# A change to a kernel

A Trainium2 kernel in raw Bass. Each change is traced through the code before it is run; then its result is given, and at the end why.

## The inputs

From the reference program:

~~~python
kernel_name = 'mk_macaron_d1_jaxref_r4_7463c1'
~~~

The reference program's inputs, by name, type and shape:

~~~text
L0_attn_x: float32 [4, 1024, 256]
L0_attn_Wq: float32 [256, 256]
L0_attn_bq: float32 [256]
L0_attn_Wk: float32 [256, 256]
L0_attn_bk: float32 [256]
L0_attn_Wv: float32 [256, 256]
L0_attn_bv: float32 [256]
L0_attn_Wo: float32 [256, 256]
L0_attn_bo: float32 [256]
L0_attn_J_attn: float32 [16, 16, 16]
L0_attn_lambda_attn: float32 []
L0_ffn_Wg: float32 [256, 8]
L0_ffn_W_in: float32 [8, 256, 1024]
L0_ffn_W_out: float32 [8, 512, 256]
~~~

## The kernel

This version passes the check below. Parts that the changes do not touch are left out, as marked.

~~~python
from contextlib import ExitStack
import concourse.bass as bass
from concourse import mybir
F32 = mybir.dt.float32
F32R = mybir.dt.float32r
BF16 = mybir.dt.bfloat16
I32 = mybir.dt.int32
ALU = mybir.AluOpType
ACT = mybir.ActivationFunctionType
AX = mybir.AxisListType
P = 128
BATCH, SEQ, D = 4, 1024, 256
TOK = BATCH * SEQ
NT = TOK // P
KD = D // P
EXP, TOPK, FF = 8, 2, 512
CAP = 1280
ST = CAP // P
KF = FF // P
NK = TOPK * NT
SLOTS = EXP * ST
NOWHERE = 1 << 20
LN_EPS = 1e-5
CHUNKS = [(0, 512), (512, 512), (1024, 256)]
class Kit:
# ... lines 26 to 33 left out
    def part(self, eng):
        eng.sem_inc(self.step_sem("parted"), 1)
    def sb(self, name, shape, dt=F32, ctx=None):
        return (ctx or self.ctx).enter_context(self.nc.sbuf_tensor(name, shape, dt))
# ... lines 38 to 44 left out
        for sems in self.kept.values():
            for sem in sems:
                eng.sem_clear(sem)
    def sem(self, name):
        return self.ctx.enter_context(self.nc.semaphore(name))
    def sems(self, prefix, names):
        return [self.sem(f"{prefix}_{n}") for n in names.split()]
def chain(kit, eng, sem):
    def link(ins):
        kit.steps[sem] = kit.steps.get(sem, 0) + 1
        ins.then_inc(kit.step_sem(sem), 1)
        eng.wait_ge(kit.step_sem(sem), kit.steps[sem])
    return link
def loop_chain(kit, eng, sem, i, steps):
    start = kit.steps.get(sem, 0)
    def link(ins):
        link.done += 1
        ins.then_inc(kit.step_sem(sem), 1)
        eng.wait_ge(kit.step_sem(sem), i * steps + (start + link.done))
    link.done = 0
    return link
def loop_done(kit, sem, link, trips, steps):
    assert link.done == steps
    kit.steps[sem] = kit.steps.get(sem, 0) + trips * steps
# ... lines 69 to 72 left out
        "before_bf": kit.sb("before_bf", [P, P], BF16),
        "ones_bf": kit.sb("ones_bf", [P, P], BF16),
        "mask": kit.sb("mask", [P, QC]),
        "rank": kit.sb("rank", [P, EXP]),
        "rank_i": kit.sb("rank_i", [P, EXP], I32),
        "spots": kit.sb("spots", [P, P]),
        "spots_i": kit.sb("spots_i", [P, P], I32),
        "lane": kit.sb("lane", [P, 1]),
        "lane_i": kit.sb("lane_i", [P, 1], I32),
        "before_tile": kit.sb("before_tile", [NK, NK]),
        "wg": kit.sb("wg", [P, KD, EXP]),
        "x": kit.sb("x_res", [P, NT * D]),
        "stats": kit.sb("stats", [P, NT, 6]),
# ... lines 86 to 91 left out
HP = 32
PACK = 6 * HD
KT = SEQ // P
QC = 512
ZEROS = TOPK * TOK // (8 * P)
def tile_stats(nc, c, t):
# ... lines 98 to 128 stand in the diff
            nc.gpsimd.memset(c["blank"][:], 0.0).then_inc(blank_ready, 1)
            for name, v in (("ident", 0.0), ("before_bf", 1.0), ("ones_bf", 1.0),
                            ("mask", 0.0), ("before_tile", 1.0)):
                link(nc.gpsimd.memset(c[name][:], v))
            link(nc.gpsimd.affine_select(out=c["ident"][:], in_=c["ident"][:], compare_op=ALU.not_equal, fill=1.0,
# ... lines 134 to 138 left out
            link(nc.gpsimd.iota(rank_i[:], pattern=[[-1, EXP]], base=EXP, channel_multiplier=0))
            link(nc.gpsimd.tensor_copy(c["rank"][:], rank_i[:]))
            link(nc.gpsimd.affine_select(out=c["before_tile"][:], in_=c["before_tile"][:], compare_op=ALU.is_ge, fill=0.0,
                                         base=-1, pattern=[[1, NK]], channel_multiplier=-1))
            link(nc.gpsimd.iota(c["spots_i"][:], pattern=[[1, P]], base=0, channel_multiplier=0))
# ... lines 144 to 150 stand in the diff
    link(nc.vector.tensor_scalar(mean, mean, 0.5, None, ALU.mult))
    link(nc.vector.tensor_tensor(a, me, mo, ALU.subtract))
    link(nc.vector.tensor_tensor(a, a, a, ALU.mult))
# ... lines 154 to 160 stand in the diff
    link(nc.vector.tensor_scalar(b, b, -0.5, 1.5, ALU.mult, ALU.add))
    link(nc.vector.tensor_tensor(rstd, a, b, ALU.mult))
NIN, NOUT = KD * 2 * FF, KF * D
W_PARTS = [(z * NIN // 2, (z + 1) * NIN // 2) for z in range(2)] + [(NIN, NIN + NOUT)]
def expert_weights(kit, ctx, r):
    sb = lambda n, dt=F32: kit.sb(f"e{r}_{n}", [P, NIN + NOUT], dt, ctx)
    whole = lambda n: kit.sb(f"e{r}_{n}", [P, SLOTS], I32, ctx)
# ... lines 168 to 178 stand in the diff
    eng.dma_start(weights["raw"][:, NIN:].rearrange("p (k d) -> p k d", k=KF),
                  w_out_dram.rearrange("e (k p) d -> p (e k) d", p=P)[:, bass.ds(e * KF, KF), :]).then_inc(sem, 16)
def route(kit, c, r, w_in_dram, w_out_dram, xn_dram, gates, held):
    nc, x, wg = kit.nc, c["x"], c["wg"]
    CH, R, AHEAD = 2, 4, 2
# ... lines 184 to 189 stand in the diff
        mean, rstd = sb("mean", [P, NT]), sb("rstd", [P, NT])
        tmp = [sb(f"tmp{i}", [P, NT]) for i in range(3)]
# ... lines 192 to 205 stand in the diff
        tp = [ps(f"tp{u}", [P, 512]) for u in range(R)]
# ... lines 207 to 213 stand in the diff
            "tiles_added ranked numbered is_made lane_made within_made column_made piece_read listed list_ready rows_out w_loaded w_split w_rest")
        with nc.Block() as block:
            @block.sync
            def _(sp):
                load_weights(nc.sync, held, w_in_dram, w_out_dram, 0, w_loaded)
                for q in range(NT // 4):
                    sp.wait_ge(normed, (q + 1) * 4)
                    sp.dma_start(xn_dram.rearrange("(t p) d -> p t d", p=P)[:, q * 4:(q + 1) * 4, :],
                                 xn[:, q * 4 * D:(q + 1) * 4 * D].rearrange("p (t d) -> p t d", d=D)).then_inc(rows_out, 16)
                sp.wait_ge(c["zeroed"], 16 * ZEROS)
            @block.gpsimd
            def _(pool):
                link = chain(kit, pool, "pool_step")
                link(nc.gpsimd.iota(number_i[:], pattern=[[1, NK]], base=1, channel_multiplier=0))
# ... lines 228 to 244 stand in the diff
                    nc.vector.tensor_tensor(prob[:], lg[i], wide(den[:]), ALU.subtract).then_inc(centred, 1)
                    dve.wait_ge(powered, i + 1)
                    link(nc.vector.reduce_sum(den[:], prob[:], AX.X))
                    link(nc.vector.reciprocal(den[:], den[:]))
# ... lines 249 to 299 stand in the diff
                link(nc.vector.tensor_scalar(second[:], tile, float(NT + 1), -float(TOK), ALU.is_ge, ALU.mult))
                link(nc.vector.tensor_scalar(row[:], tile, float(P), -float(P), ALU.mult, ALU.add))
                link(nc.vector.tensor_tensor(row[:], row[:], lane, ALU.add))
# ... lines 303 to 319 stand in the diff
                        act.wait_ge(logits_done, t - R + 1)
                    nc.scalar.copy(xnT[t % R][:].rearrange("p k q -> p (k q)"), tp[t % R][:, 0:D]).then_inc(xnT_ready, 1)
# ... lines 322 to 327 stand in the diff
                for t in range(U + AHEAD, U + AHEAD + R):
                    turn(t)
                act.wait_ge(w_loaded, 32)
# ... lines 331 to 342 stand in the diff
                    pe.wait_ge(normed, t + 1)
                    if t >= R:
                        pe.wait_ge(xnT_ready, t - R + 1)
                    for k in range(KD):
                        last = nc.tensor.transpose(tp[t % R][:, k * P:(k + 1) * P], xn[:, t * D + k * P:t * D + (k + 1) * P], c["ident"][:])
                    last.then_inc(tposed, 1)
                def project(t):
                    pe.wait_ge(xnT_ready, t + 1)
# ... lines 351 to 382 stand in the diff
        ps = lambda n, s: kit.ps(f"e{r}_{n}", s, ctx)
        w_raw, w_hi, w_lo = held["raw"], held["hi"], held["lo"]
        slots, slots_in, y_row = held["slots"], held["slots_in"], held["y_row"]
        s_hi, s_lo = sb("s_hi", [P, KD, CAP], F32R), sb("s_lo", [P, KD, CAP], F32R)
# ... lines 387 to 390 left out
        res = [sb(f"res{u}", [P, D]) for u in range(4)]
        tp = ps("tp", [P, KD, 512])
        a_ps = [ps(f"a{u}", [P, 512]) for u in range(2)]
        g_ps = [ps(f"g{u}", [P, 512]) for u in range(2)]
        o_ps = [ps(f"o{u}", [P, 512]) for u in range(2)]
        (w_loaded, w_split, w_rest, s_tposed, s_hi_done, s_lo_done, a_done, g_done, gelu_done, hid_done,
         h_hi_done, h_lo_done, o_done, res_ready) = kit.sems_again(
            "experts", "w_loaded w_split w_rest s_tposed s_hi_done s_lo_done a_done g_done gelu_done hid_done "
            "h_hi_done h_lo_done o_done res_ready")
        y_sent = kit.sems(f"e{r}_y_sent", "0 1 2 3")
        NC, NW = len(CHUNKS), len(W_PARTS)
        w_in_at = lambda w, k, f: w[:, k * 2 * FF + f * P:k * 2 * FF + (f + 1) * P]
        w_out_at = lambda w, k: w[:, NIN + k * D:NIN + (k + 1) * D]
        HID0, O0, RES0, Y0 = 2, 2 * ST, 2, 16
        RB = len(res)
        sent_in = lambda q, n: len([m for m in range(n) if m % RB == q])
        BODY = 2 * ST
# ... lines 408 to 416 left out
        with nc.Block() as block:
            @block.sync
            def _(sp):
                sp.sem_inc(w_rest, NW)
                for e in range(1, EXP):
                    sp.wait_ge(w_rest, e * NW)
                    load_weights(nc.sync, held, w_in_dram, w_out_dram, e, w_loaded)
# ... lines 424 to 434 stand in the diff
                        pool.wait_ge(res_ready, e * ST + j + 1 + RES0)
                        kit.part(pool)
                        b = e % 2 * ST + j
                        at = e * ST + j
                        nc.gpsimd.indirect_dma_start(ydram, bass.IndirectOffsetOnAxis(ap=y_row[:, at:at + 1], axis=0), res[b % RB][:], None,
                                                     bounds_check=last_row, oob_is_err=False).then_inc(y_sent[b % RB], 16)
                for e in range(EXP):
# ... lines 442 to 449 stand in the diff
                    pool.wait_ge(y_sent[q], Y0 + EXP // 2 * SENT)
            @block.vector
            def _(dve):
                dve.sem_inc(o_done, O0)
                def slots_lo(e, ci):
                    c0, n = CHUNKS[ci]
                    dve.wait_ge(s_hi_done, e * NC + ci + 1)
                    nc.vector.tensor_tensor(s_lo[:, :, c0:c0 + n], tp[:, :, 0:n],
                                            s_hi[:, :, c0:c0 + n].bitcast(F32), ALU.subtract).then_inc(s_lo_done, 1)
                def body(i, u, more):
                    e = i * 2 + u
                    def hidden(ci):
                        n = CHUNKS[ci][1]
                        h = (u * NC + ci) % 2
                        c0 = CHUNKS[ci - 2][0] + CHUNKS[ci - 2][1] - (0 if ci >= 2 else CAP)
                        dve.wait_ge(o_done, e * ST + c0 // P + O0)
                        for f in range(KF):
# ... lines 467 to 471 left out
                            nc.vector.tensor_tensor(hid[q][:, 0:n], act_a[q][:, 0:n], g_ps[q][:, 0:n],
                                                    ALU.mult).then_inc(hid_done, 1)
# ... lines 474 to 476 left out
                            nc.vector.tensor_tensor(h_lo[h][:, f, 0:n], hid[q][:, 0:n],
                                                    h_hi[h][:, f, 0:n].bitcast(F32), ALU.subtract).then_inc(h_lo_done, 1)
                    def weights_rest(z):
                        a, b = W_PARTS[z]
                        dve.wait_ge(w_split, e * NW + z + 1)
                        nc.vector.tensor_tensor(w_lo[1 - u][:, a:b], w_raw[:, a:b], w_hi[1 - u][:, a:b].bitcast(F32),
                                                ALU.subtract).then_inc(w_rest, 1)
# ... lines 484 to 499 left out
            def _(act):
                act.sem_inc(hid_done, HID0)
                act.sem_inc(h_lo_done, HID0)
                def slots_hi(e, ci):
                    c0, n = CHUNKS[ci]
                    act.wait_ge(s_tposed, e * NC + ci + 1)
                    nc.scalar.copy(s_hi[:, :, c0:c0 + n], tp[:, :, 0:n]).then_inc(s_hi_done, 1)
                def body(i, u, more):
# ... lines 508 to 516 left out
                    def results(ci):
                        c0, n = CHUNKS[ci]
                        for j in range(c0 // P, (c0 + n) // P):
# ... lines 520 to 522 left out
                            act.wait_ge(y_sent[b % RB], Y0 + SENT * i + b // RB * 16)
                            nc.scalar.copy(res[b % RB][:], o_ps[(u * ST + j) % 2][:, 0:D]).then_inc(res_ready, 1)
                    def weights_high(z):
                        a, b = W_PARTS[z]
                        if z == 0:
                            act.wait_ge(w_loaded, (e + 1) * 32)
                            act.wait_ge(o_done, e * ST + O0)
                        nc.scalar.copy(w_hi[1 - u][:, a:b], w_raw[:, a:b]).then_inc(w_split, 1)
# ... lines 531 to 549 left out
                in_turn(nc.scalar, body)
            @block.tensor
            def _(pe):
                pe.sem_inc(s_lo_done, 1)
# ... lines 554 to 561 stand in the diff
                            at = (c0 // P + j) * D + k * P
                            last = nc.tensor.transpose(tp[:, k, j * P:(j + 1) * P], slots[u][:, at:at + P], c["ident"][:])
                    last.then_inc(s_tposed, 1)
                def body(i, u, more):
                    e = i * 2 + u
                    def up(ci):
                        c0, n = CHUNKS[ci]
                        pe.wait_ge(s_lo_done, e * NC + ci + 2)
                        if ci == 0:
                            pe.wait_ge(w_rest, (e + 1) * NW)
                        for f in range(KF):
# ... lines 573 to 575 left out
                            for half, bank, done in ((0, a_ps, a_done), (KF, g_ps, g_done)):
                                terms = [(w, s, k) for k in range(KD)
                                         for w, s in ((w_hi[u], s_hi), (w_hi[u], s_lo), (w_lo[u], s_hi))]
                                for z, (w, s, k) in enumerate(terms):
                                    last = nc.tensor.matmul(bank[q][:, 0:n], w_in_at(w, k, half + f),
                                                            s[:, k, c0:c0 + n], start=(z == 0),
                                                            stop=(z == len(terms) - 1))
                                last.then_inc(done, 1)
                    def down(ci):
                        c0, n = CHUNKS[ci]
                        h = (u * NC + ci) % 2
                        pe.wait_ge(h_lo_done, e * NC * KF + (ci + 1) * KF + HID0)
                        for j in range(n // P):
# ... lines 589 to 592 left out
                            for z, (w, s, k) in enumerate(terms):
                                last = nc.tensor.matmul(o_ps[(u * ST + c0 // P + j) % 2][:, 0:D],
# ... lines 595 to 612 left out
def combine(kit, c, r, ydram, gates, out_dram, proj=None):
    nc, x = kit.nc, c["x"]
    U, NB = 4, 4
    with ExitStack() as ctx:
        y = [kit.sb(f"c{r}_y{u}", [P, TOPK, U, D], F32, ctx) for u in range(NB)]
        scaled, first, mixed, stored, stats_done = kit.sems_again("combine", "scaled first mixed stored stats_done")
        y_in = kit.sems_again("combine_y_in", "0 1 2 3")
        gate = lambda k, t: gates[:].rearrange("p k t -> p (k t)")[:, bass.ds(t + k * NT, 1)]
        with nc.Block() as block:
            @block.sync
            def _(sp):
# ... lines 624 to 647 left out
            def _(pool):
                with nc.gpsimd.Fori(0, NT // U // NB) as i:
                    for u in range(NB):
                        s = i * NB + u
                        pool.wait_ge(scaled, (s + 1) * U)
                        kit.part(pool)
                        xs = x[:, bass.ds(s * (U * D), U * D)]
                        nc.gpsimd.tensor_tensor(xs, xs, y[u][:, 0, :, :].rearrange("p t d -> p (t d)"), ALU.add).then_inc(first, 1)
            @block.vector
            def _(dve):
# ... lines 658 to 674 left out
                    nc.vector.tensor_tensor(proj["lo"][:], proj["raw"][:], proj["hi"][:].bitcast(F32), ALU.subtract).then_inc(proj["split"], 1)
                    nc.vector.tensor_scalar(proj["bias"][:, 2, :], proj["bias"][:, 0, :], 0.25, None, ALU.mult).then_inc(proj["split"], 1)
            @block.scalar
            def _(act):
                with nc.scalar.Fori(0, NT // U // NB) as i:
                    for u in range(NB):
                        s = i * NB + u
                        act.wait_ge(y_in[u], (i + 1) * 16 * TOPK)
                        for v in range(U):
                            nc.scalar.activation(y[u][:, 0, v, :], y[u][:, 0, v, :], ACT.Copy, scale=gate(0, s * U + v)).then_inc(scaled, 1)
                if proj is not None:
                    act.wait_ge(proj["in"], proj["loads"] * 16)
                    nc.scalar.copy(proj["hi"][:], proj["raw"][:]).then_inc(proj["split"], 1)
PROJ_W = 3 * KD * D
def projections(kit, ctx, w):
    sb = lambda n, s, dt=F32: kit.sb(f"q_{n}", s, dt, ctx)
    proj = {"w": w, "raw": sb("w_raw", [P, PROJ_W + KD * P]), "loads": 3 + 2 * KD + 2 + 1,
            "hi": sb("w_hi", [P, PROJ_W + KD * P], F32R), "lo": sb("w_lo", [P, PROJ_W + KD * P], F32R),
# ... lines 693 to 711 left out
    for t, to, at, n in ((qp, 0, 0, 4 * HD), (qp, 4 * HD, 0, 2 * HD), (kp, 0, 4 * HD, 2 * HD), (kp, 2 * HD, 4 * HD, 4 * HD)):
# ... lines 713 to 722 left out
    U = QC // P
    with ExitStack() as ctx:
        sb = lambda n, s, dt=F32: kit.sb(f"q_{n}", s, dt, ctx)
        ps = lambda n, s: kit.ps(f"q_{n}", s, ctx)
        mean, rstd = sb("mean", [P, NT]), sb("rstd", [P, NT])
        tmp = [sb(f"tmp{i}", [P, NT]) for i in range(3)]
# ... lines 729 to 789 left out
            def _(pool):
                nc.gpsimd.memset(vals[:], 0.0).then_inc(v_ready, 1)
                pool.wait_ge(v_ready, 1)
                nc.gpsimd.memset(vals[:, :, :, HD:HD + 1], 1.0).then_inc(v_ready, 1)
                with nc.gpsimd.Fori(0, 2 * BATCH) as i:
                    for g in range(KD):
                        for n, (name, hi, lo) in enumerate((("q", Q_HI, Q_LO), ("k", K_HI, K_LO), ("tk", TK_HI, TK_LO))):
                            pool.wait_ge(hi_done, i * 10 + g * 5 + (1, 3, 4)[n])
                            nc.gpsimd.tensor_tensor(pack[g][:, lo, :], full[name][g][:], pack[g][:, hi, :].bitcast(F32),
                                                    ALU.subtract).then_inc(pool_lo, 1)
# ... lines 800 to 937 left out
EARLY = (BATCH - 1) * HEADS * 2
def of_heads(o_dram):
    return o_dram.rearrange("g (j r) (a c) -> (g j) r a c", j=GH, a=2)
def attend(kit, c, packs, v_dram, o_dram, inv_dram, bo_dram, group, group_in):
    nc, x = kit.nc, c["x"]
    GROUPS = BATCH * NG
    NB = 3
# ... lines 945 to 952 left out
    UNITS = [(0, 0), (3, 0), (1, 0), (4, 0), (2, 0), (5, 0), (4, 1), (6, 0), (5, 1), (7, 0), (6, 1), (7, 1)]
    NU = len(UNITS)
    with ExitStack() as ctx:
        sb = lambda n, s, dt=F32: kit.sb(f"a_{n}", s, dt, ctx)
        ps = lambda n, s: kit.ps(f"a_{n}", s, ctx)
        tiles = [group] + [group_tiles(kit, ctx, u) for u in range(1, NB)]
# ... lines 959 to 966 left out
        sums = sb("sums", [EARLY, QC])
        s_ps = [ps(f"s{u}", [P, 2 * QC]) for u in range(2)]
        NM = 3
# ... lines 970 to 982 left out
        TURNS = {7: (0, 0), 13: (0, 1), 19: (0, 2), 1: (-1, 3)}
# ... lines 984 to 1014 left out
        with nc.Block() as block:
# ... lines 1016 to 1143 left out
            def _(pe):
# ... lines 1145 to 1191 left out
                def body(i, u, left):
                    g = i * NB + u
                    for s in range(NS):
                        for j in range(GH):
# ... lines 1196 to 1204 left out
                            if s:
                                blocks = STEPS[s - 1][1]
                                when = {1: (3,), 2: (1, 3), 3: (2, 3)}[len(blocks)]
                                part = {j_: blocks[n:n + 1] if n + 1 < len(when) else blocks[n:] for n, j_ in enumerate(when)}.get(j)
# ... lines 1209 to 1227 left out
def project_out(kit, c, o_dram, inv_dram, wo_dram):
    nc, x = kit.nc, c["x"]
    U = QC // P
    with ExitStack() as ctx:
        wo = kit.sb("p_wo", [P, KD, D], F32, ctx)
        sums = kit.sb("p_sums", [P, QC], F32, ctx)
        o, inv, mean = ([kit.sb(f"p_{n}{u}", [P, KD, QC], F32, ctx) for u in range(2)] for n in ("o", "inv", "mean"))
        NY = U
        y_ps = [kit.ps(f"p_y{u}", [P, QC], ctx) for u in range(NY)]
        wo_in, sums_in, inverted, inv_out, averaged, y_done, y_read, stats_done = kit.sems(
# ... lines 1238 to 1241 left out
        with nc.Block() as block:
            @block.sync
            def _(sp):
# ... lines 1245 to 1266 left out
            def _(dve):
                dve.wait_ge(sums_in, 16)
                nc.vector.reciprocal(sums[EARLY:, :], sums[EARLY:, :]).then_inc(inverted, 1)
                with nc.vector.Fori(0, BATCH) as b:
                    def add(half):
                        for u in range(U):
                            t = (b * 2 + half) * U + u
                            dve.wait_ge(y_done, 2 * U + t + 1)
                            xt = x[:, bass.ds(t * D, D)]
                            nc.vector.tensor_tensor(xt, y_ps[u % NY][:, 0:D], xt, ALU.add).then_inc(y_read, 1)
                        for u in range(U):
                            t = (b * 2 + half) * U + u
                            dve.wait_ge(y_read, NY + t + 1)
                            tile_stats(nc, c, t).then_inc(stats_done, 1)
                    add(0)
                    add(1)
                dve.wait_ge(stats_done, NT)
            @block.gpsimd
            def _(pool):
                pool.sem_inc(y_done, 2 * U)
                with nc.gpsimd.Fori(0, BATCH) as b:
                    for half in range(2):
                        pool.wait_ge(o_in[half], (b + 1) * NL * 16)
                        kit.part(pool)
                        pool.wait_ge(y_done, (b * 2 + half + 1) * U)
                        nc.gpsimd.tensor_tensor(mean[half][:], o[half][:], inv[half][:], ALU.mult).then_inc(averaged, 1)
            @block.tensor
            def _(pe):
                pe.wait_ge(wo_in, 16)
                pe.sem_inc(y_read, NY)
                with nc.tensor.Fori(0, BATCH) as b:
                    for half in range(2):
                        i = b * 2 + half
                        pe.wait_ge(averaged, i + 1 + 2)
                        for u in range(U):
                            t = i * U + u
                            pe.wait_ge(y_read, t + 1)
                            for k in range(KD):
                                last = nc.tensor.matmul(y_ps[u % NY][:, 0:D], mean[half][:, k, u * P:(u + 1) * P], wo[:, k, :],
                                                        start=(k == 0), stop=(k == KD - 1))
                            last.then_inc(y_done, 1)
def program(nc, x, w, out):
    with ExitStack() as ctx:
        kit = Kit(nc, ctx)
        c = constants(kit)
        gates = kit.sb("gates", [P, TOPK, NT])
# ... lines 1313 to 1319 stand in the diff
        inv_dram = scratch("inverse_sums", (P, QC))
        def mixture(r):
# ... lines 1322 to 1328 stand in the diff
            mixture(0)
        with ExitStack() as attention:
            group = group_tiles(kit, attention, 0)
            group_in = kit.sem("a_loaded_0")
# ... lines 1333 to 1366 left out
~~~

## The check

Each version is built for the chip and then run in the instruction-level simulator with its race detector on. The run must end, and the outputs must be finite and agree with the reference within bounds. A version can fail by a data race, a semaphore race, a deadlock, NaN or inf, wrong values, a read of memory that it has not written, or a refusal by the build. The simulator fills memory that was never written with NaN and refuses most reads of bytes that still belong to an earlier tile. The race detector takes semaphore waits and drains, with what follows from them, as order. Queue order serves between TensorE's matmuls and transposes, except in the row-tile case below; on another engine it does not order a compute instruction's write after an earlier compute instruction's read, whatever the distance. It also counts as data races, when nothing orders them, two engines on one PSUM bank and 32-partition quadrant, reads included; two matmuls from different row tiles of one tiling mode into one bank and quadrant; and two Pool instructions in which different Q7 cores both read or both write the same 16 partitions, the cores being counted from each operand's start partition. A wait on an engine's compute instruction covers its earlier compute instructions. Most reads of SBUF or PSUM bytes last written under another tensor's name are refused, padding included.

## Change 1, to the kernel above

~~~diff
--- before.py
+++ after.py
@@ -98,31 +98,23 @@
     return nc.vector.bn_stats(c["stats"][:].rearrange("p t s -> p (t s)")[:, bass.ds(t * 6, 6)], c["x"][:, bass.ds(t * D, D)])
 def build_constants(kit, c, x_dram, wg_dram, ydram):
     nc = kit.nc
-    stats_done, wg_in, blank_ready = kit.sems("const", "stats_done wg_in blank_ready")
+    wg_in, blank_ready = kit.sems("const", "wg_in blank_ready")
     c["zeroed"] = kit.sem("zeroed")
-    x_in = kit.sems("const_x_in", "0 1 2 3")
+    c["x_in"] = kit.sems("const_x_in", "0 1 2 3")
     rank_i = c["rank_i"]
     with nc.Block() as block:
         @block.sync
         def _(sp):
             xv = x_dram.rearrange("(t p) d -> p t d", p=P)
+            sp.dma_start(c["wg"][:], wg_dram.rearrange("(k p) e -> p k e", p=P)).then_inc(wg_in, 16)
             for q in range(4):
                 n = NT // 4
                 sp.dma_start(c["x"][:, q * n * D:(q + 1) * n * D].rearrange("p (t d) -> p t d", d=D),
-                             xv[:, q * n:(q + 1) * n, :]).then_inc(x_in[q], 16)
-            sp.dma_start(c["wg"][:], wg_dram.rearrange("(k p) e -> p k e", p=P)).then_inc(wg_in, 16)
+                             xv[:, q * n:(q + 1) * n, :]).then_inc(c["x_in"][q], 16)
             sp.wait_ge(blank_ready, 1)
             for q in range(ZEROS):
                 sp.dma_start(ydram[q * 8 * P:(q + 1) * 8 * P, :].rearrange("(p j) c -> p (j c)", p=P), c["blank"][:]).then_inc(c["zeroed"], 16)
             sp.wait_ge(wg_in, 16)
-        @block.vector
-        def _(dve):
-            for q in range(4):
-                dve.wait_ge(x_in[q], 16)
-                with nc.vector.Fori(0, NT // 4 // 4) as i:
-                    for u in range(4):
-                        tile_stats(nc, c, i * 4 + (q * NT // 4 + u)).then_inc(stats_done, 1)
-            dve.wait_ge(stats_done, NT)
         @block.gpsimd
         def _(pool):
             link = chain(kit, pool, "pool_step")
@@ -144,7 +136,7 @@
             link(nc.gpsimd.tensor_copy(c["spots"][:], c["spots_i"][:]))
             link(nc.gpsimd.iota(c["lane_i"][:], pattern=[[0, 1]], base=0, channel_multiplier=1))
             link(nc.gpsimd.tensor_copy(c["lane"][:], c["lane_i"][:]))
-def rstd_of(nc, link, mean, rstd, stats, tmp, root_ready, act_ready):
+def rstd_of(nc, link, mean, rstd, stats, tmp, root_ready, act_ready, turn=1):
     me, qe, mo, qo = stats[:, :, 1], stats[:, :, 2], stats[:, :, 4], stats[:, :, 5]
     a, b, ve = tmp
     link(nc.vector.tensor_tensor(mean, me, mo, ALU.add))
@@ -154,7 +146,7 @@
     link(nc.vector.tensor_tensor(b, qe, qo, ALU.add))
     link(nc.vector.tensor_scalar(b, b, 1.0 / D, LN_EPS, ALU.mult, ALU.add))
     nc.vector.scalar_tensor_tensor(ve, a, 0.25, b, ALU.mult, ALU.add).then_inc(root_ready, 1)
-    nc.vector.wait_ge(act_ready, 1)
+    nc.vector.wait_ge(act_ready, turn)
     link(nc.vector.reciprocal(a, rstd))
     link(nc.vector.tensor_tensor(b, a, a, ALU.mult))
     link(nc.vector.tensor_tensor(b, b, ve, ALU.mult))
@@ -168,11 +160,20 @@
     return {"raw": sb("w_raw"), "hi": [sb(f"w_hi{u}", F32R) for u in range(2)], "lo": [sb(f"w_lo{u}", F32R) for u in range(2)],
             "token": whole("token"), "y_row": whole("y_row"),
             "slots": [kit.sb(f"e{r}_slots{u}", [P, ST * D], F32, ctx) for u in range(2)],
-            "slots_in": kit.sems(f"e{r}_slots_in", "0 1")}
-def gather_slots(pool, held, xn_dram, e, j):
-    at = e * ST + j
-    pool.indirect_dma_start(held["slots"][e % 2][:, j * D:(j + 1) * D], None, xn_dram,
-                            bass.IndirectOffsetOnAxis(ap=held["token"][:, at:at + 1], axis=0)).then_inc(held["slots_in"][e % 2], 16)
+            "slots_in": [kit.sems(f"e{r}_slots_in{u}", "0 1 2") for u in range(2)]}
+def chunk_of(j):
+    return [ci for ci, (c0, n) in enumerate(CHUNKS) if c0 <= j * P < c0 + n][0]
+def gather_slots(pool, held, xn_dram, e):
+    IN_FLIGHT = 2
+    tiles = lambda ci: CHUNKS[ci][1] // P
+    for j in range(ST):
+        if j >= IN_FLIGHT:
+            ci = chunk_of(j - IN_FLIGHT)
+            pool.wait_ge(held["slots_in"][e % 2][ci], (e // 2 * tiles(ci) + j - IN_FLIGHT - CHUNKS[ci][0] // P + 1) * 16)
+        at = e * ST + j
+        pool.indirect_dma_start(held["slots"][e % 2][:, j * D:(j + 1) * D], None, xn_dram,
+                                bass.IndirectOffsetOnAxis(ap=held["token"][:, at:at + 1], axis=0)).then_inc(
+                                    held["slots_in"][e % 2][chunk_of(j)], 16)
 def load_weights(eng, weights, w_in_dram, w_out_dram, e, sem):
     eng.dma_start(weights["raw"][:, 0:NIN].rearrange("p (k f) -> p k f", k=KD),
                   w_in_dram.rearrange("e (k p) f -> p (e k) f", p=P)[:, bass.ds(e * KD, KD), :]).then_inc(sem, 16)
@@ -184,6 +185,7 @@
     U = NT // CH
     PIECES = 4
     N = NK // PIECES
+    HALVES = [slice(0, U), slice(U, NT)] if r == 0 else [slice(0, NT)]
     with ExitStack() as ctx:
         sb = lambda n, s, dt=F32: kit.sb(f"r{r}_{n}", s, dt, ctx)
         ps = lambda n, s: kit.ps(f"r{r}_{n}", s, ctx)
@@ -192,14 +194,14 @@
         xn = sb("xn", [P, NT * D])
         xnT = [sb(f"xnT{u}", [P, KD, P]) for u in range(R)]
         prob, pick = sb("prob", [P, U, EXP]), sb("pick", [P, U, EXP])
-        hot, spot = (sb(n, [P, TOPK, NT, EXP]) for n in ("hot", "spot"))
-        hot_bf = sb("hot_bf", [P, TOPK, NT, EXP], BF16)
+        hot, spot = (sb(n, [P, NK, EXP]) for n in ("hot", "spot"))
+        hot_bf = sb("hot_bf", [P, NK, EXP], BF16)
         earlier = sb("earlier", [NK, NK, EXP], BF16)
-        best, rk, slot, keep, column, within = (sb(n, [P, TOPK, NT]) for n in ("best", "rk", "slot", "keep", "column", "within"))
+        best, rk, slot, keep, column, within = (sb(n, [P, NK]) for n in ("best", "rk", "slot", "keep", "column", "within"))
         slot_i, tile_i, within_i, number_i = (sb(n, [P, NK], I32) for n in ("slot_i", "tile_i", "within_i", "number_i"))
         number = sb("number", [P, NK])
         den, sums = sb("den", [P, U]), sb("sums", [P, NT])
-        is_within = sb("is_within", [P, NK, P], BF16)
+        is_within = [sb(f"is_within{u}", [P, N, P], BF16) for u in range(2)]
         is_column = [sb(f"is_column{u}", [P, N, SLOTS], BF16) for u in range(2)]
         valued = [sb(f"valued{u}", [P, N, 2 * SLOTS], BF16) for u in range(2)]
         row, none, second = sb("row", [P, SLOTS]), sb("none", [P, SLOTS]), sb("second", [P, SLOTS])
@@ -207,7 +209,12 @@
         lg_ps = [ps(f"lg{i}", [P, 512]) for i in range(CH)]
         rank_ps, list_ps = ps("rank", [P, 512]), ps("list", [P, 512])
         lg = [a[:, 0:U * EXP].rearrange("p (t e) -> p t e", e=EXP) for a in lg_ps]
-        listed_ps, per_tile = list_ps[:, 0:2 * SLOTS], list_ps[0:NK, 2 * SLOTS:2 * SLOTS + EXP]
+        listed_ps = list_ps[:, 0:2 * SLOTS]
+        per_tile = [list_ps[0:U, 256:256 + EXP], lg_ps[1][0:NK, 256:256 + EXP]]
+        PLACED = [slice(0, U), slice(U, NK)]
+        rank_of = [lg_ps[0][:, 384:384 + U * EXP], rank_ps[:, 0:(NK - U) * EXP]]
+        assert U == N
+        stats_done = kit.sem(f"r{r}_stats_done")
         (root_ready, root_done, normed, tposed, xnT_ready, logits_done, centred, powered, hot_ready, tiles_counted,
          tiles_added, ranked, numbered, is_made, lane_made, within_made, column_made, piece_read, listed, list_ready, rows_out, w_loaded, w_split, w_rest) = kit.sems_again(
             "route", "root_ready root_done normed tposed xnT_ready logits_done centred powered hot_ready tiles_counted "
@@ -228,17 +235,24 @@
                 nc.gpsimd.tensor_copy(number[:], number_i[:]).then_inc(numbered, 1)
                 pool.wait_ge(rows_out, 16 * (NT // 4))
                 pool.wait_ge(list_ready, 2)
-                for j in range(ST):
-                    gather_slots(nc.gpsimd, held, xn_dram, 0, j)
+                gather_slots(nc.gpsimd, held, xn_dram, 0)
             @block.vector
             def _(dve):
                 link = chain(kit, dve, "dve_step")
-                rstd_of(nc, link, mean[:], rstd[:], c["stats"], [a[:] for a in tmp], root_ready, root_done)
-                for t in range(NT):
-                    nc.vector.tensor_scalar(xn[:, t * D:(t + 1) * D], x[:, t * D:(t + 1) * D], mean[:, t:t + 1],
-                                            rstd[:, t:t + 1], ALU.subtract, ALU.mult).then_inc(normed, 1)
+                def normalize(tiles, part):
+                    rstd_of(nc, link, mean[:, tiles], rstd[:, tiles], c["stats"][:, tiles, :], [a[:, tiles] for a in tmp],
+                            root_ready, root_done, part + 1)
+                    for t in range(NT)[tiles]:
+                        nc.vector.tensor_scalar(xn[:, t * D:(t + 1) * D], x[:, t * D:(t + 1) * D], mean[:, t:t + 1],
+                                                rstd[:, t:t + 1], ALU.subtract, ALU.mult).then_inc(normed, 1)
+                for part, tiles in enumerate(HALVES):
+                    if r == 0:
+                        for t in range(NT)[tiles]:
+                            dve.wait_ge(c["x_in"][t // (NT // 4)], 16)
+                            tile_stats(nc, c, t).then_inc(stats_done, 1)
+                        dve.wait_ge(stats_done, tiles.stop)
+                    normalize(tiles, part)
                 def choose(i):
-                    tiles = slice(i * U, (i + 1) * U)
                     wide = lambda a: a.unsqueeze(2).to_broadcast([P, U, EXP])
                     dve.wait_ge(logits_done, (i + 1) * U)
                     link(nc.vector.reduce_max(den[:], lg[i], AX.X))
@@ -249,51 +263,56 @@
                     link(nc.vector.tensor_tensor(prob[:], prob[:], wide(den[:]), ALU.mult))
                     rank = c["rank"][:].unsqueeze(1).to_broadcast([P, U, EXP])
                     for k in range(TOPK):
-                        link(nc.vector.reduce_max(best[:, k, tiles], prob[:], AX.X))
-                        link(nc.vector.tensor_tensor(pick[:], prob[:], wide(best[:, k, tiles]), ALU.is_ge))
+                        kts = slice(k * NT + i * U, k * NT + (i + 1) * U)
+                        link(nc.vector.reduce_max(best[:, kts], prob[:], AX.X))
+                        link(nc.vector.tensor_tensor(pick[:], prob[:], wide(best[:, kts]), ALU.is_ge))
                         link(nc.vector.tensor_tensor(pick[:], pick[:], rank, ALU.mult))
-                        link(nc.vector.reduce_max(rk[:, k, tiles], pick[:], AX.X))
-                        link(nc.vector.tensor_tensor(hot[:, k, tiles, :], rank, wide(rk[:, k, tiles]), ALU.is_equal))
+                        link(nc.vector.reduce_max(rk[:, kts], pick[:], AX.X))
+                        link(nc.vector.tensor_tensor(hot[:, kts, :], rank, wide(rk[:, kts]), ALU.is_equal))
+                        nc.vector.tensor_copy(hot_bf[:, kts, :], hot[:, kts, :]).then_inc(hot_ready, 1)
                         if k == 0:
-                            link(nc.vector.scalar_tensor_tensor(prob[:], hot[:, 0, tiles, :], -2.0, prob[:], ALU.mult, ALU.add))
-                    nc.vector.tensor_copy(hot_bf[:, :, tiles, :], hot[:, :, tiles, :]).then_inc(hot_ready, 1)
-                choose(0)
-                dve.wait_ge(w_split, 1)
-                nc.vector.tensor_tensor(held["lo"][0][:], held["raw"][:], held["hi"][0][:].bitcast(F32),
-                                        ALU.subtract).then_inc(w_rest, 1)
-                choose(1)
-                flat = lambda a: a[:].rearrange("p k t -> p (k t)")
-                dve.wait_ge(tiles_counted, 1)
-                nc.vector.tensor_tensor(earlier[:], c["before_tile"][:].unsqueeze(2).to_broadcast([NK, NK, EXP]),
-                                        per_tile.unsqueeze(1).to_broadcast([NK, NK, EXP]), ALU.mult).then_inc(tiles_added, 1)
-                dve.wait_ge(ranked, 1)
-                ranks = rank_ps[:].rearrange("p (k t e) -> p k t e", k=TOPK, e=EXP)
-                link(nc.vector.tensor_tensor(spot[:], ranks, hot[:], ALU.mult))
-                link(nc.vector.reduce_sum(slot[:], spot[:], AX.X))
-                link(nc.vector.tensor_copy(slot_i[:], flat(slot)))
-                link(nc.vector.tensor_scalar(within_i[:], slot_i[:], P - 1, None, ALU.bitwise_and))
-                link(nc.vector.tensor_copy(flat(within), within_i[:]))
-                link(nc.vector.tensor_scalar(tile_i[:], slot_i[:], 7, None, ALU.arith_shift_right))
-                link(nc.vector.tensor_copy(flat(column), tile_i[:]))
-                link(nc.vector.scalar_tensor_tensor(column[:], rk[:], -float(ST), column[:], ALU.mult, ALU.add))
-                link(nc.vector.tensor_scalar(keep[:], slot[:], float(CAP), None, ALU.is_lt))
-                link(nc.vector.tensor_scalar(column[:], column[:], float(EXP * ST + SLOTS), None, ALU.add))
-                link(nc.vector.tensor_tensor(column[:], column[:], keep[:], ALU.mult))
-                link(nc.vector.tensor_scalar(column[:], column[:], -float(SLOTS), None, ALU.add))
-                dve.wait_ge(numbered, 1)
-                for z in range(PIECES):
+                            link(nc.vector.scalar_tensor_tensor(prob[:], hot[:, kts, :], -2.0, prob[:], ALU.mult, ALU.add))
+                def place(i):
+                    kts, tiles = PLACED[i], PLACED[i].stop
+                    n = kts.stop - kts.start
+                    dve.wait_ge(tiles_counted, i + 1)
+                    nc.vector.tensor_tensor(earlier[0:tiles, kts, :], c["before_tile"][0:tiles, kts].unsqueeze(2).to_broadcast([tiles, n, EXP]),
+                                            per_tile[i].unsqueeze(1).to_broadcast([tiles, n, EXP]), ALU.mult).then_inc(tiles_added, 1)
+                    dve.wait_ge(ranked, i + 1)
+                    dve.wait_ge(hot_ready, (1, CH * TOPK)[i])
+                    link(nc.vector.tensor_tensor(spot[:, kts, :], rank_of[i].rearrange("p (a e) -> p a e", e=EXP), hot[:, kts, :], ALU.mult))
+                    link(nc.vector.reduce_sum(slot[:, kts], spot[:, kts, :], AX.X))
+                    link(nc.vector.tensor_copy(slot_i[:, kts], slot[:, kts]))
+                    link(nc.vector.tensor_scalar(within_i[:, kts], slot_i[:, kts], P - 1, None, ALU.bitwise_and))
+                    link(nc.vector.tensor_copy(within[:, kts], within_i[:, kts]))
+                    link(nc.vector.tensor_scalar(tile_i[:, kts], slot_i[:, kts], 7, None, ALU.arith_shift_right))
+                    link(nc.vector.tensor_copy(column[:, kts], tile_i[:, kts]))
+                    link(nc.vector.scalar_tensor_tensor(column[:, kts], rk[:, kts], -float(ST), column[:, kts], ALU.mult, ALU.add))
+                    link(nc.vector.tensor_scalar(keep[:, kts], slot[:, kts], float(CAP), None, ALU.is_lt))
+                    link(nc.vector.tensor_scalar(column[:, kts], column[:, kts], float(EXP * ST + SLOTS), None, ALU.add))
+                    link(nc.vector.tensor_tensor(column[:, kts], column[:, kts], keep[:, kts], ALU.mult))
+                    link(nc.vector.tensor_scalar(column[:, kts], column[:, kts], -float(SLOTS), None, ALU.add))
+                def one_hots(z):
                     kts = slice(z * N, (z + 1) * N)
                     if z >= 2:
                         dve.wait_ge(lane_made, z - 1)
                     nc.vector.tensor_tensor(is_column[z % 2][:], c["spots"][:, 0:SLOTS].unsqueeze(1).to_broadcast([P, N, SLOTS]),
-                                            flat(column)[:, kts].unsqueeze(2).to_broadcast([P, N, SLOTS]), ALU.is_equal).then_inc(is_made, 1)
-                    nc.vector.tensor_tensor(is_within[:, kts, :], c["spots"][:].unsqueeze(1).to_broadcast([P, N, P]),
-                                            flat(within)[:, kts].unsqueeze(2).to_broadcast([P, N, P]), ALU.is_equal).then_inc(within_made, 1)
-                    dve.wait_ge(is_made, z + 1)
+                                            column[:, kts].unsqueeze(2).to_broadcast([P, N, SLOTS]), ALU.is_equal).then_inc(is_made, 1)
                     if z >= 2:
                         dve.wait_ge(piece_read, z - 1)
+                    nc.vector.tensor_tensor(is_within[z % 2][:], c["spots"][:].unsqueeze(1).to_broadcast([P, N, P]),
+                                            within[:, kts].unsqueeze(2).to_broadcast([P, N, P]), ALU.is_equal).then_inc(within_made, 1)
+                    dve.wait_ge(is_made, z + 1)
                     nc.vector.tensor_tensor(valued[z % 2][:, :, SLOTS:], is_column[z % 2][:],
                                             number[:, kts].unsqueeze(2).to_broadcast([P, N, SLOTS]), ALU.mult).then_inc(column_made, 1)
+                choose(0)
+                place(0)
+                dve.wait_ge(numbered, 1)
+                one_hots(0)
+                choose(1)
+                place(1)
+                for z in range(1, PIECES):
+                    one_hots(z)
                 dve.wait_ge(listed, 1)
                 lane, tile = listed_ps[:, 0:SLOTS], listed_ps[:, SLOTS:]
                 link(nc.vector.tensor_scalar(none[:], tile, 0.0, float(NOWHERE), ALU.is_equal, ALU.mult))
@@ -303,17 +322,21 @@
                 link(nc.vector.tensor_tensor(second[:], second[:], row[:], ALU.add))
                 nc.vector.tensor_scalar(held["token"][:], second[:], 0.0, None, ALU.max).then_inc(list_ready, 1)
                 nc.vector.tensor_tensor(held["y_row"][:], row[:], none[:], ALU.add).then_inc(list_ready, 1)
+                dve.wait_ge(w_split, 1)
+                nc.vector.tensor_tensor(held["lo"][0][:], held["raw"][:], held["hi"][0][:].bitcast(F32),
+                                        ALU.subtract).then_inc(w_rest, 1)
                 link(nc.vector.tensor_tensor(best[:], best[:], keep[:], ALU.mult))
-                link(nc.vector.tensor_tensor(sums[:], best[:, 0, :], best[:, 1, :], ALU.add))
+                link(nc.vector.tensor_tensor(sums[:], best[:, 0:NT], best[:, NT:], ALU.add))
                 link(nc.vector.tensor_scalar(sums[:], sums[:], 1e-9, None, ALU.max))
                 link(nc.vector.reciprocal(sums[:], sums[:]))
                 link(nc.vector.tensor_scalar(sums[:], sums[:], 0.5, None, ALU.mult))
                 for k in range(TOPK):
-                    link(nc.vector.tensor_tensor(gates[:, k, :], best[:, k, :], sums[:], ALU.mult))
+                    link(nc.vector.tensor_tensor(gates[:, k, :], best[:, k * NT:(k + 1) * NT], sums[:], ALU.mult))
             @block.scalar
             def _(act):
-                act.wait_ge(root_ready, 1)
-                nc.scalar.activation(rstd[:], tmp[2][:], ACT.Sqrt).then_inc(root_done, 1)
+                for part, tiles in enumerate(HALVES):
+                    act.wait_ge(root_ready, part + 1)
+                    nc.scalar.activation(rstd[:, tiles], tmp[2][:, tiles], ACT.Sqrt).then_inc(root_done, 1)
                 def turn(t):
                     act.wait_ge(tposed, t + 1)
                     if t >= R:
@@ -322,6 +345,11 @@
                 def exponentials(i):
                     act.wait_ge(centred, i + 1)
                     nc.scalar.activation(prob[:], prob[:], ACT.Exp).then_inc(powered, 1)
+                def by_lane(z):
+                    act.wait_ge(is_made, z + 1)
+                    if z >= 2:
+                        act.wait_ge(piece_read, z - 1)
+                    nc.scalar.activation(valued[z % 2][:, :, 0:SLOTS], is_column[z % 2][:], ACT.Copy, scale=c["lane"][:, 0:1]).then_inc(lane_made, 1)
                 for t in range(U + AHEAD):
                     turn(t)
                 exponentials(0)
@@ -331,12 +359,10 @@
                 nc.scalar.copy(held["hi"][0][:], held["raw"][:]).then_inc(w_split, 1)
                 for t in range(U + AHEAD + R, NT):
                     turn(t)
+                by_lane(0)
                 exponentials(1)
-                for z in range(PIECES):
-                    act.wait_ge(is_made, z + 1)
-                    if z >= 2:
-                        act.wait_ge(piece_read, z - 1)
-                    nc.scalar.activation(valued[z % 2][:, :, 0:SLOTS], is_column[z % 2][:], ACT.Copy, scale=c["lane"][:, 0:1]).then_inc(lane_made, 1)
+                for z in range(1, PIECES):
+                    by_lane(z)
             @block.tensor
             def _(pe):
                 def transposes(t):
@@ -351,32 +377,43 @@
                     for k in range(KD):
                         last = nc.tensor.matmul(lg[t // U][:, t % U, :], xnT[t % R][:, k, :], wg[:, k, :], start=(k == 0), stop=(k == KD - 1))
                     last.then_inc(logits_done, 1)
+                def count(i):
+                    pe.wait_ge(hot_ready, (1, CH * TOPK)[i])
+                    for e in range(EXP):
+                        last = nc.tensor.matmul(per_tile[i][:, e:e + 1], hot_bf[:, 0:PLACED[i].stop, e], c["ones_bf"][:, 0:1], start=True, stop=True)
+                    last.then_inc(tiles_counted, 1)
+                    nc.tensor.matmul(rank_of[i], c["before_bf"][:], hot_bf[:, PLACED[i], :].rearrange("p a e -> p (a e)"), start=True, stop=False)
+                def rank(i):
+                    tiles = PLACED[i].stop
+                    pe.wait_ge(tiles_added, i + 1)
+                    nc.tensor.matmul(rank_of[i], c["ones_bf"][0:tiles, :], earlier[0:tiles, PLACED[i], :].rearrange("p a e -> p (a e)"),
+                                     start=False, stop=True).then_inc(ranked, 1)
+                def enlist(z):
+                    pe.wait_ge(within_made, z + 1)
+                    pe.wait_ge(column_made, z + 1)
+                    pe.wait_ge(lane_made, z + 1)
+                    for v in range(N):
+                        last = nc.tensor.matmul(listed_ps, is_within[z % 2][:, v, :], valued[z % 2][:, v, :],
+                                                start=(z == 0 and v == 0), stop=(z == PIECES - 1 and v == N - 1))
+                    last.then_inc(piece_read, 1)
                 for t in range(AHEAD):
                     transposes(t)
                 for t in range(NT):
                     if t + AHEAD < NT:
                         transposes(t + AHEAD)
                     project(t)
-                pe.wait_ge(hot_ready, CH)
-                hot_of = hot_bf[:].rearrange("p k t e -> p (k t) e")
-                for e in range(EXP):
-                    last = nc.tensor.matmul(per_tile[:, e:e + 1], hot_of[:, :, e], c["ones_bf"][:, 0:1], start=True, stop=True)
-                last.then_inc(tiles_counted, 1)
-                nc.tensor.matmul(rank_ps[:], c["before_bf"][:], hot_bf[:].rearrange("p k t e -> p (k t e)"), start=True, stop=False)
-                pe.wait_ge(tiles_added, 1)
-                nc.tensor.matmul(rank_ps[:], c["ones_bf"][0:NK, :], earlier[:].rearrange("p a e -> p (a e)"),
-                                 start=False, stop=True).then_inc(ranked, 1)
-                for kt in range(NK):
-                    if kt % N == 0:
-                        pe.wait_ge(within_made, kt // N + 1)
-                        pe.wait_ge(column_made, kt // N + 1)
-                        pe.wait_ge(lane_made, kt // N + 1)
-                    last = nc.tensor.matmul(listed_ps, is_within[:, kt, :], valued[kt // N % 2][:, kt % N, :], start=(kt == 0), stop=(kt == NK - 1))
-                    if kt % N == N - 1:
-                        last.then_inc(piece_read, 1)
+                    if t == U + 5:
+                        count(0)
+                    if t == U + 8:
+                        rank(0)
+                enlist(0)
+                count(1)
+                rank(1)
+                for z in range(1, PIECES):
+                    enlist(z)
                 pe.wait_ge(piece_read, PIECES)
                 pe.sem_inc(listed, 1)
-def experts(kit, c, r, w_in_dram, w_out_dram, xn_dram, ydram, spare, held):
+def experts(kit, c, r, w_in_dram, w_out_dram, xn_dram, ydram, held):
     nc = kit.nc
     with ExitStack() as ctx:
         sb = lambda n, s, dt=F32: kit.sb(f"e{r}_{n}", s, dt, ctx)
@@ -424,11 +461,8 @@
             @block.gpsimd
             def _(pool):
                 last_row = nc.gpsimd.to_reg(TOPK * TOK - 1)
-                link = chain(kit, pool, "pool_step")
                 for q in range(RB):
-                    link(nc.gpsimd.memset(res[q][:], 0.0))
-                for q in range(RB):
-                    nc.gpsimd.dma_start(spare[q], res[q][:, 0:16]).then_inc(y_sent[q], Y0)
+                    pool.sem_inc(y_sent[q], Y0)
                 def send(e, ci):
                     c0, n = CHUNKS[ci]
                     for j in range(c0 // P, (c0 + n) // P):
@@ -442,8 +476,7 @@
                     if e + 1 < EXP:
                         if e:
                             pool.wait_ge(s_tposed, e * NC)
-                        for j in range(ST):
-                            gather_slots(nc.gpsimd, held, xn_dram, e + 1, j)
+                        gather_slots(nc.gpsimd, held, xn_dram, e + 1)
                     for ci in range(NC):
                         send(e, ci)
                 for q in range(RB):
@@ -554,8 +587,7 @@
                 pe.sem_inc(res_ready, RES0)
                 def transposes(e, u, tile, ci):
                     c0, n = CHUNKS[ci]
-                    if ci == 0:
-                        pe.wait_ge(slots_in[u], (tile + 1) * 16 * ST)
+                    pe.wait_ge(slots_in[u][ci], (tile + 1) * 16 * (n // P))
                     pe.wait_ge(s_lo_done, e * NC + ci + 1)
                     for j in range(n // P):
                         for k in range(KD):
@@ -1313,7 +1345,6 @@
         scratch = lambda name, shape: nc.dram_tensor(name, shape, F32, kind="Internal").ap()
         xn_dram = scratch("normalized", (TOK, D))
         ydram = scratch("choice_rows", (TOPK * TOK, D))
-        spare = scratch("spare", (4, P, 16))
         packs = scratch("packs", (BATCH * NG, 8, GH * HD, SEQ))
         v_dram = scratch("values", (BATCH * NG, KT, P, GH * HP))
         o_dram = scratch("attended", (BATCH * NG, P, SEQ))
@@ -1322,7 +1353,7 @@
             with ExitStack() as both:
                 held = expert_weights(kit, both, r)
                 route(kit, c, r, w["W_in"], w["W_out"], xn_dram, gates, held)
-                experts(kit, c, r, w["W_in"], w["W_out"], xn_dram, ydram, spare, held)
+                experts(kit, c, r, w["W_in"], w["W_out"], xn_dram, ydram, held)
         with ExitStack() as first:
             c["blank"] = kit.sb("blank", [P, 8 * D], F32, first)
             build_constants(kit, c, x, w["Wg"], ydram)
~~~

### Trace

1. The diff, in order.
- build_constants: `stats_done` and the vector block go. `x_in` becomes `c["x_in"]`, and the `wg` load moves first.
- rstd_of: gains `turn`.
- expert_weights/gather_slots: `slots_in` becomes three semaphores per buffer, and the gather gains a throttle wait with IN_FLIGHT = 2.
- route buffers: flat NK shapes; `is_within` in two pieces; `per_tile` and `rank_of` placed in list_ps, lg_ps and rank_ps; new `stats_done`.
- route vector: two halves for r=0, then choose/place/one_hots interleaved; the `lo` subtraction moves later.
- route scalar and tensor: by_lane, count, rank, enlist.
- experts: `spare` and the memsets of `res` go, `pool.sem_inc(y_sent[q], Y0)` comes in; PE waits per chunk on slots_in.

2. Is x complete before it is read? The removed vector block carried the waits on x_in. For r=0, each tile now has `dve.wait_ge(c["x_in"][t // (NT // 4)], 16)` before tile_stats: t=0 uses semaphore 0, t=16 semaphore 2, t=31 semaphore 3. Each semaphore has one DMA. `dve.wait_ge(stats_done, tiles.stop)` gives 16, then 32. Normalisation reads x after those waits. `wg` is still awaited by sync. For r=1 there is one slice and turn 1. This closes.

3. Do the halves of rstd_of hang? ACT waits root_ready 1, then 2, before its turns, and DVE waits root_done 1, then 2. Between them DVE needs nothing from PE. The slices of tmp, mean and rstd are disjoint. No cycle.

4. Does the interleaving in route deadlock? U=16, AHEAD=2, R=4. At t=21 PE runs count(0) and waits hot_ready 1. DVE choose(0) needs logits_done 16, already passed, and exponentials(0), which ACT runs after turn 17; turn 17 needs tposed 18, also passed. At t=24, rank(0) needs tiles_added 1, which place(0) gives after tiles_counted 1. ACT reaches turns 22..31 after w_loaded 32, and sync loads those weights first. by_lane(0) needs is_made 1, made before choose(1). enlist(0) needs within_made, column_made and lane_made at 1. exponentials(1) follows by_lane(0). At the end z=3 waits piece_read 2, from enlist(1). Everything progresses.

5. PSUM banks. SLOTS=80, so listed_ps is columns 0:160 and per_tile[0] is 256:264 of list_ps. rank_of[0] is columns 384:512 of lg_ps[0], whose logits take 0:128. PE starts it only after hot_ready 1, which follows both DVE reads of lg[0]. Between count(0) and rank(0), projections 22..24 write lg_ps[1], so no start clears the bits of lg_ps[0]. per_tile[1] lies in lg_ps[1], after hot_ready 4, hence after the reads of lg[1]. rank_of[1] is 384 columns. The enlist group stays open in list_ps while count(1) writes lg_ps[1] and rank_ps. DVE's read of per_tile[0] ends before tiles_added 1. No collision, and no lost partial sum.

6. Are ranks still right? PLACED[0] is 0:16 (choice 0, tiles 0..15), and all its predecessors lie in 0:16. PLACED[1] is 16:64 with counts over 0:64. The order by kt is kept. hot_bf 0:16 is counted at hot_ready 1, which is the k=0 copy of choose(0). The values hold.

7. Reuse of is_column, is_within and valued. At z=2 DVE waits lane_made 1 for ACT's read. Its own read in the multiply of z=0 precedes the is_column write of z=1, whose is_made 2 was awaited, so that read is covered. is_within[0] and valued[0] wait piece_read 1, from enlist(0). ACT waits the same. Closed.

8. The new gather. For e=0, chunk_of(0..3)=0. j=0 and j=1 are issued with no wait, both adding 16 to slots_in[0][0]. At j=2 ci=chunk_of(0)=0 and the wait is (0 + 2 - 2 - 0 + 1)*16 = 16. Which DMA supplies that 16? Both are in flight on one semaphore. The Trainium skill on DMA says the sixteen engines finish independently, each posting +1, and that with two DMAs in flight on one semaphore, a wait for the first can pass on the second's increments. So the wait at 16 can be met by gather 0, by gather 1 or by a mixture. Does queue order on Pool help? The same page says two DMAs through one engine are not ordered in completion.

9. Middle and last trips. j=3 waits 32, with gathers 1 and 2 possibly outstanding. j=6 waits chunk 0 at (6-2-0+1)*16=80? Correction: chunk_of(4)=1, so it waits slots_in[0][1] at (4-4+1)*16=16, with gathers 4 and 5 both on that semaphore. j=9 waits chunk 1 at 64, the total of that chunk, and is unambiguous. The partial waits recur for each e. Does anything split them? No: IN_FLIGHT is 2 and consecutive j share the chunk's semaphore. The data are safe, since PE waits for the chunk total (64, 64, 32 for the first e), but the throttle wait itself is ambiguous. The older streams in the code avoid this with y_sent by slot, y_in by u, or full totals.

10. `pool.sem_inc(y_sent[q], Y0)` puts 16 on a semaphore that DMAs then raise. The Trainium skill's DMA rules ask that a DMA semaphore be dedicated and zero at first DMA use. This is a second doubt, later in time. res is written by ACT before each send, so dropping the memsets leaves no unwritten read. Transposes wait per chunk, and chunk totals for tile+1 are exact, since gathers for e+1 wait s_tposed e*3.

11. Net semaphores grow by nine; the total cannot be formed. Space barely grows, because is_within shrinks from 64 to 32 entries.

12. Ranking: the throttle wait at j=2 in route's first gather is met first and is ambiguous on every schedule that leaves both gathers in flight. The sem_inc on y_sent comes after. The forecast is a semaphore race.

Verdict before the run: it fails with a semaphore race (chance of passing: 22 in 100).

### Result

The version failed with a semaphore race.

~~~text
SemaphoreRace: Pool (I-154) waits for semaphore $108 e0_slots_in0_0 >= 16, which can be met by Pool (I-148) (incremented it to 16) and also by Pool (I-151) (incremented it to 32): on hardware the wait may pass after either.
~~~

## Trying a fix

Steps 8 and 9 found this. `e0_slots_in0_0 >= 16` is the wait at `j=2` of expert 0; I-148 is gather 0, reaching 16, and I-151 gather 1, reaching 32. Here, with a throttle that waits for partial counts, the two gathers in flight get separate semaphores, at the shared helper and PE's wait.

~~~diff
--- before.py
+++ after.py
@@ -161,18 +161,14 @@
             "token": whole("token"), "y_row": whole("y_row"),
             "slots": [kit.sb(f"e{r}_slots{u}", [P, ST * D], F32, ctx) for u in range(2)],
-            "slots_in": [kit.sems(f"e{r}_slots_in{u}", "0 1 2") for u in range(2)]}
-def chunk_of(j):
-    return [ci for ci, (c0, n) in enumerate(CHUNKS) if c0 <= j * P < c0 + n][0]
+            "slots_in": [kit.sems(f"e{r}_slots_in{u}", "0 1") for u in range(2)]}
+IN_FLIGHT = 2
 def gather_slots(pool, held, xn_dram, e):
-    IN_FLIGHT = 2
-    tiles = lambda ci: CHUNKS[ci][1] // P
     for j in range(ST):
         if j >= IN_FLIGHT:
-            ci = chunk_of(j - IN_FLIGHT)
-            pool.wait_ge(held["slots_in"][e % 2][ci], (e // 2 * tiles(ci) + j - IN_FLIGHT - CHUNKS[ci][0] // P + 1) * 16)
+            pool.wait_ge(held["slots_in"][e % 2][j % IN_FLIGHT], (e // 2 * (ST // IN_FLIGHT) + j // IN_FLIGHT) * 16)
         at = e * ST + j
         pool.indirect_dma_start(held["slots"][e % 2][:, j * D:(j + 1) * D], None, xn_dram,
                                 bass.IndirectOffsetOnAxis(ap=held["token"][:, at:at + 1], axis=0)).then_inc(
-                                    held["slots_in"][e % 2][chunk_of(j)], 16)
+                                    held["slots_in"][e % 2][j % IN_FLIGHT], 16)
 def load_weights(eng, weights, w_in_dram, w_out_dram, e, sem):
     eng.dma_start(weights["raw"][:, 0:NIN].rearrange("p (k f) -> p k f", k=KD),
@@ -588,5 +584,6 @@
                 def transposes(e, u, tile, ci):
                     c0, n = CHUNKS[ci]
-                    pe.wait_ge(slots_in[u][ci], (tile + 1) * 16 * (n // P))
+                    for q in range(IN_FLIGHT):
+                        pe.wait_ge(slots_in[u][q], tile * (16 * (ST // IN_FLIGHT)) + 16 * ((c0 + n) // P // IN_FLIGHT))
                     pe.wait_ge(s_lo_done, e * NC + ci + 1)
                     for j in range(n // P):
~~~

Gather `j` now starts only after gather `j - 2`, the previous one on its semaphore, so Pool's count has one source. PE waits for 2, 4 and 5 gathers per parity, plus 5 per earlier tile; later increments follow the counted ones. Buffer reuse still follows `s_tposed`. Four semaphores replace six per mixture. The remaining risks are the `sem_inc` on `y_sent`, whose first DMA finds it at 16, and hidden faults in the rearranged routing. Passing is more likely than not. Chance of passing: 77 in 100.

The patched version stopped with an error in the simulator.

~~~text
RuntimeError: Attempt to update semaphore #152 e0_y_sent_0 in software dma but it must start at 0 and instead its value is 16
~~~

### A second try, on top of the first

The first race is gone; a second fault that it hid now shows, the one step 10 doubted. The change's `pool.sem_inc(y_sent[q], Y0)` puts 16 on `e0_y_sent_0`, semaphore #152. Pool's first `indirect_dma_start` then adds to it, and a software DMA's semaphore must start at 0. The Trainium skill's DMA page asks the same. The 16 lets ACT's waits on `y_sent` pass for the first result in each of the four `res` buffers. A repair has to leave `y_sent` to the DMAs and still hold ACT's copy of result m until send m - 4 has completed. Restoring `spare` and the memsets would undo the change's aim. Instead Pool waits for that send and raises an ordinary semaphore, `res_free`, which starts with credit for four buffers.

~~~diff
--- before.py
+++ after.py
@@ -432,8 +432,9 @@
             "h_hi_done h_lo_done o_done res_ready")
         y_sent = kit.sems(f"e{r}_y_sent", "0 1 2 3")
+        res_free = kit.sem(f"e{r}_res_free")
         NC, NW = len(CHUNKS), len(W_PARTS)
         w_in_at = lambda w, k, f: w[:, k * 2 * FF + f * P:k * 2 * FF + (f + 1) * P]
         w_out_at = lambda w, k: w[:, NIN + k * D:NIN + (k + 1) * D]
-        HID0, O0, RES0, Y0 = 2, 2 * ST, 2, 16
+        HID0, O0, RES0, Y0 = 2, 2 * ST, 2, 0
         RB = len(res)
         sent_in = lambda q, n: len([m for m in range(n) if m % RB == q])
@@ -458,9 +459,12 @@
             def _(pool):
                 last_row = nc.gpsimd.to_reg(TOPK * TOK - 1)
-                for q in range(RB):
-                    pool.sem_inc(y_sent[q], Y0)
+                pool.sem_inc(res_free, RB)
                 def send(e, ci):
                     c0, n = CHUNKS[ci]
                     for j in range(c0 // P, (c0 + n) // P):
+                        m = e * ST + j
+                        if m >= RB:
+                            pool.wait_ge(y_sent[m % RB], m // RB * 16)
+                            pool.sem_inc(res_free, 1)
                         pool.wait_ge(res_ready, e * ST + j + 1 + RES0)
                         kit.part(pool)
@@ -550,5 +554,5 @@
                             act.wait_ge(o_done, m + 1 + O0)
                             b = u * ST + j
-                            act.wait_ge(y_sent[b % RB], Y0 + SENT * i + b // RB * 16)
+                            act.wait_ge(res_free, e * ST + j + 1)
                             nc.scalar.copy(res[b % RB][:], o_ps[(u * ST + j) % 2][:, 0:D]).then_inc(res_ready, 1)
                     def weights_high(z):
~~~

Each `y_sent` starts at 0 and has one send in flight. Before result m Pool has raised `res_free` to m + 1, after send m - 4, so ACT's wait orders the reuse of `res`. Pool releases before it waits on `res_ready`, so those two waits form no cycle. One semaphore is added per mixture, fewer than the gather repair freed. Left-out uses of `e`, `SENT` or `Y0`, and faults further on in the run, remain the risk; passing is likely. Chance of passing: 80 in 100.

The patched version passed the check.

The run confirms both repairs in the simulator; the patched version was not run on a chip. The second try names Pool's first `indirect_dma_start` as the one that met the 16; it is the first one in `send`, since the gathers issued before it in that block are `indirect_dma_start` too and raise `slots_in`. The patch cures the faults and keeps the throttle, without `spare` or the memsets. It gives up an overlap: for an expert between the first and the last, `res_free` for its first results is raised only after Pool has passed the next expert's gathers, so ACT's copies can wait behind them although `res` is free. The ACT edit relied on left-out lines for `e`; the build accepted it.

## Why change 1 failed

For the gathers the rule is in the race message, and the Trainium skill's DMA page agrees: sixteen engines finish independently, so two DMAs in flight on one semaphore can fill each other's count. Before the change there was no throttle: an expert's ten gathers shared a semaphore that PE awaited only at the total.

The second fault has its own rule, stated by the simulator, and more widely by the same page: a semaphore that a software DMA raises must be 0 at its first DMA use. Before the change only DMAs raised each `y_sent`, the first into `spare`, so the 16 came from a DMA.

On a chip the throttle wait could pass early, but it guards no data: PE still waits for chunk totals 64, 64 and 32. More than two gathers in flight would be the only effect of this wait that the printed code shows (not run).

The trace in hindsight. The forecast was right. Step 8 decided it, with the value 16 and the two gathers.

Step 9 has one false statement: "consecutive j share the chunk's semaphore". Gathers 3 and 4 fall in chunks 0 and 1, and gathers 7 and 8 in chunks 1 and 2. At j=5 the wait is 64, the whole of chunk 0, and is unambiguous, as is the one at j=9. Step 11 says that space barely grows, but no buffer in the diff grows and `is_within` halves, so the space shrinks.

Step 10's doubt about `pool.sem_inc(y_sent[q], Y0)` was right: it became the error of the first try's run, which the race had hidden. The pass of the patched version supports steps 2 to 7, whose lines the patches leave alone, in the simulator only.

To carry over. When a change adds a wait for a partial count to a stream of DMAs, list which DMAs can be in flight on that semaphore at the wait. A value below the total issued so far is ambiguous if a later one shares it and was issued with no wait for the earlier ones to land. Check too that each semaphore a software DMA raises is still 0 at its first DMA: a starting credit on it can come from such a DMA, as it did before the change, or go on a separate semaphore.
